# Start-up order of the decoder kernel: placing the second self-attention pair's preparation, the first constants and the first residual updates inside the main sequence loop

A Trainium2 kernel in Tile, reviewed for correctness before it was run.

## The reference

~~~python
import numpy as np
import jax
import jax.numpy as jnp
def _softmax(x, axis=-1):
    return jax.nn.softmax(x, axis=axis)
def _gelu(x):
    return jax.nn.gelu(x, approximate=True)
def _silu(x):
    return jax.nn.silu(x)
def _sigmoid(x):
    return jax.nn.sigmoid(x)
def _layernorm(x, axis=-1, eps=1e-05):
    m = jnp.mean(x, axis=axis, keepdims=True)
    v = jnp.var(x, axis=axis, keepdims=True)
    return (x - m) / jnp.sqrt(v + eps)
def _scatter_add(tgt, idx, src, axis=0):
    return tgt.at[idx].add(src)
def _segment_sum(src, seg, n):
    return jax.ops.segment_sum(src, seg, n)
kernel_name = 'mk_decoder_preln_d1_seqx_r8_994773'
def setup_inputs(seed: int=0):
    np.random.seed(seed)
    _w = jnp.asarray
    def _rec_inputs():
        import jax
        import jax.numpy as jnp
        _rk = jax.random.key(seed)
        x = -0.0002928 + 1 * jax.random.normal(jax.random.fold_in(_rk, 1), (32, 128, 128), jnp.float32)
        _lenS = 128 - jax.random.randint(jax.random.fold_in(_rk, 7), (32,), 0, max(1, 128 // 4) + 1, jnp.int32)
        _lenS2 = 128 - jax.random.randint(jax.random.fold_in(_rk, 8), (32,), 0, max(1, 128 // 4) + 1, jnp.int32)
        _ctx_1024P = jax.random.normal(jax.random.fold_in(_rk, 11), (32, 16, 128), jnp.float32)
        _ctx_1024c = jax.random.dirichlet(jax.random.fold_in(_rk, 511), 0.3 * jnp.ones((16,), jnp.float32), (32, 128))
        _ctx_1024t = jnp.einsum('bsk,bkd->bsd', _ctx_1024c, _ctx_1024P)
        _ctx_1024t = _ctx_1024t * jax.lax.rsqrt(jnp.mean(jnp.square(_ctx_1024t)) + 1e-12) * 0.953939
        ctx_1024 = -1.39393e-06 + 0.999914 * (_ctx_1024t + 0.3 * jax.random.normal(jax.random.fold_in(_rk, 611), (32, 128, 128), jnp.float32))
        return (x, ctx_1024)
    x, ctx_1024 = _rec_inputs()
    def _L0_attn_setup():
        import jax, jax.numpy as jnp
        import numpy as np
        N_HEAD = 16
        WINDOW = 128
        CAUSAL = False
        def _window_attention(x, w_in, b_in, w_out, b_out):
            B, T, D = x.shape
            H = N_HEAD
            hd = D // H
            scale = 1.0 / jnp.sqrt(jnp.float32(hd))
            qkv = jnp.einsum('btd,ed->bte', x, w_in) + b_in
            q, k, v = jnp.split(qkv, 3, axis=-1)
            q = q.reshape(B, T, H, hd).transpose(0, 2, 1, 3)
            k = k.reshape(B, T, H, hd).transpose(0, 2, 1, 3)
            v = v.reshape(B, T, H, hd).transpose(0, 2, 1, 3)
            scores = jnp.einsum('bhqd,bhkd->bhqk', q, k) * scale
            idx = jnp.arange(T)
            diff = idx[:, None] - idx[None, :]
            if CAUSAL:
                allowed = (diff >= 0) & (diff <= WINDOW)
            else:
                allowed = jnp.abs(diff) <= WINDOW
            NEG = jnp.float32(-1e+30)
            scores = jnp.where(allowed[None, None, :, :], scores, NEG)
            attn = jax.nn.softmax(scores, axis=-1)
            ctx = jnp.einsum('bhqk,bhkd->bhqd', attn, v)
            ctx = ctx.transpose(0, 2, 1, 3).reshape(B, T, D)
            out = jnp.einsum('btd,ed->bte', ctx, w_out) + b_out
            return x + out
        key = jax.random.key(seed)
        ks = jax.random.split(key, 5)
        B, T, D = (1, 512, 128)
        x = jax.random.normal(ks[0], (B, T, D), dtype=jnp.float32)
        w_in = jax.random.normal(ks[1], (3 * D, D), dtype=jnp.float32) * 0.02
        b_in = jax.random.normal(ks[2], (3 * D,), dtype=jnp.float32) * 0.02
        w_out = jax.random.normal(ks[3], (D, D), dtype=jnp.float32) * 0.02
        b_out = jax.random.normal(ks[4], (D,), dtype=jnp.float32) * 0.02
        return {'x': x, 'w_in': w_in, 'b_in': b_in, 'w_out': w_out, 'b_out': b_out}
    _L0_attn_all = _L0_attn_setup()
    _L0_attn_in = {k: v for k, v in _L0_attn_all.items() if k in ('w_in', 'b_in', 'w_out', 'b_out')}
    del _L0_attn_all
    def _L0_xattn_setup():
        import jax, jax.numpy as jnp
        import numpy as np
        B, L, DIM = (2, 256, 128)
        H, DH, W = (16, 64, 32)
        ROPE_BASE = 10000.0
        def _rope(x):
            l, d = (x.shape[1], x.shape[3])
            freqs = 1.0 / ROPE_BASE ** (jnp.arange(0, d, 2, dtype=jnp.float32) / d)
            ang = jnp.arange(l, dtype=jnp.float32)[:, None] * freqs[None, :]
            cos = jnp.cos(ang)[None, :, None, :].astype(x.dtype)
            sin = jnp.sin(ang)[None, :, None, :].astype(x.dtype)
            xe, xo = (x[..., 0::2], x[..., 1::2])
            ye = xe * cos - xo * sin
            yo = xe * sin + xo * cos
            return jnp.stack([ye, yo], axis=-1).reshape(x.shape)
        key = jax.random.key(seed)
        ks = jax.random.split(key, 7)
        sh = (B, L, DIM)
        return {'q': jax.random.normal(ks[0], sh, jnp.float32), 'k': jax.random.normal(ks[1], sh, jnp.float32), 'v': jax.random.normal(ks[2], sh, jnp.float32), 'wq': jax.random.normal(ks[3], (H * DH, DIM), jnp.float32) * 0.02, 'wk': jax.random.normal(ks[4], (H * DH, DIM), jnp.float32) * 0.02, 'wv': jax.random.normal(ks[5], (H * DH, DIM), jnp.float32) * 0.02, 'wo': jax.random.normal(ks[6], (DIM, H * DH), jnp.float32) * 0.02}
    _L0_xattn_all = _L0_xattn_setup()
    _L0_xattn_in = {k: v for k, v in _L0_xattn_all.items() if k in ('wq', 'wk', 'wv', 'wo')}
    del _L0_xattn_all
    def _L0_ffn_setup():
        import jax, jax.numpy as jnp
        import numpy as np
        B, T, C, H, E = (1, 32, 128, 256, 8)
        STD = 0.02
        key = jax.random.key(seed)
        ks = jax.random.split(key, 8)
        f32 = jnp.float32
        return {'x': jax.random.normal(ks[0], (B, T, C), f32), 'up': jax.random.normal(ks[1], (E, H, C), f32) * STD, 'gate': jax.random.normal(ks[2], (E, H, C), f32) * STD, 'down': jax.random.normal(ks[3], (E, C, H), f32) * STD, 'router': jax.random.normal(ks[4], (E, C), f32) * STD, 'w_up_s': jax.random.normal(ks[5], (H, C), f32) * STD, 'w_gate_s': jax.random.normal(ks[6], (H, C), f32) * STD, 'w_down_s': jax.random.normal(ks[7], (C, H), f32) * STD}
    _L0_ffn_all = _L0_ffn_setup()
    _L0_ffn_in = {k: v for k, v in _L0_ffn_all.items() if k in ('up', 'gate', 'down', 'router', 'w_up_s', 'w_gate_s', 'w_down_s')}
    del _L0_ffn_all
    return {'x': x, 'ctx_1024': ctx_1024, 'L0_attn_w_in': _L0_attn_in['w_in'], 'L0_attn_b_in': _L0_attn_in['b_in'], 'L0_attn_w_out': _L0_attn_in['w_out'], 'L0_attn_b_out': _L0_attn_in['b_out'], 'L0_xattn_wq': _L0_xattn_in['wq'], 'L0_xattn_wk': _L0_xattn_in['wk'], 'L0_xattn_wv': _L0_xattn_in['wv'], 'L0_xattn_wo': _L0_xattn_in['wo'], 'L0_ffn_up': _L0_ffn_in['up'], 'L0_ffn_gate': _L0_ffn_in['gate'], 'L0_ffn_down': _L0_ffn_in['down'], 'L0_ffn_router': _L0_ffn_in['router'], 'L0_ffn_w_up_s': _L0_ffn_in['w_up_s'], 'L0_ffn_w_gate_s': _L0_ffn_in['w_gate_s'], 'L0_ffn_w_down_s': _L0_ffn_in['w_down_s']}
def reference(x, ctx_1024, L0_attn_w_in, L0_attn_b_in, L0_attn_w_out, L0_attn_b_out, L0_xattn_wq, L0_xattn_wk, L0_xattn_wv, L0_xattn_wo, L0_ffn_up, L0_ffn_gate, L0_ffn_down, L0_ffn_router, L0_ffn_w_up_s, L0_ffn_w_gate_s, L0_ffn_w_down_s):
    import jax
    import jax.numpy as jnp
    def _L0_attn_ref(x, w_in, b_in, w_out, b_out):
        import jax, jax.numpy as jnp
        import numpy as np
        N_HEAD = 16
        WINDOW = 128
        CAUSAL = False
        def _window_attention(x, w_in, b_in, w_out, b_out):
            B, T, D = x.shape
            H = N_HEAD
            hd = D // H
            scale = 1.0 / jnp.sqrt(jnp.float32(hd))
            qkv = jnp.einsum('btd,ed->bte', x, w_in) + b_in
            q, k, v = jnp.split(qkv, 3, axis=-1)
            q = q.reshape(B, T, H, hd).transpose(0, 2, 1, 3)
            k = k.reshape(B, T, H, hd).transpose(0, 2, 1, 3)
            v = v.reshape(B, T, H, hd).transpose(0, 2, 1, 3)
            scores = jnp.einsum('bhqd,bhkd->bhqk', q, k) * scale
            idx = jnp.arange(T)
            diff = idx[:, None] - idx[None, :]
            if CAUSAL:
                allowed = (diff >= 0) & (diff <= WINDOW)
            else:
                allowed = jnp.abs(diff) <= WINDOW
            NEG = jnp.float32(-1e+30)
            scores = jnp.where(allowed[None, None, :, :], scores, NEG)
            attn = jax.nn.softmax(scores, axis=-1)
            ctx = jnp.einsum('bhqk,bhkd->bhqd', attn, v)
            ctx = ctx.transpose(0, 2, 1, 3).reshape(B, T, D)
            out = jnp.einsum('btd,ed->bte', ctx, w_out) + b_out
            return x + out
        return _window_attention(x, w_in, b_in, w_out, b_out)
    def _L0_xattn_ref(q, k, v, wq, wk, wv, wo):
        import jax, jax.numpy as jnp
        import numpy as np
        B, L, DIM = (2, 256, 128)
        H, DH, W = (16, 64, 32)
        ROPE_BASE = 10000.0
        def _rope(x):
            l, d = (x.shape[1], x.shape[3])
            freqs = 1.0 / ROPE_BASE ** (jnp.arange(0, d, 2, dtype=jnp.float32) / d)
            ang = jnp.arange(l, dtype=jnp.float32)[:, None] * freqs[None, :]
            cos = jnp.cos(ang)[None, :, None, :].astype(x.dtype)
            sin = jnp.sin(ang)[None, :, None, :].astype(x.dtype)
            xe, xo = (x[..., 0::2], x[..., 1::2])
            ye = xe * cos - xo * sin
            yo = xe * sin + xo * cos
            return jnp.stack([ye, yo], axis=-1).reshape(x.shape)
        b, l, _ = q.shape
        qh = (q @ wq.T).reshape(b, l, H, DH)
        kh = (k @ wk.T).reshape(b, l, H, DH)
        vh = (v @ wv.T).reshape(b, l, H, DH).transpose(0, 2, 1, 3)
        qh = _rope(qh).transpose(0, 2, 1, 3)
        kh = _rope(kh).transpose(0, 2, 1, 3)
        scores = jnp.einsum('bhqd,bhkd->bhqk', qh, kh) * DH ** (-0.5)
        i = jnp.arange(l)[:, None]
        j = jnp.arange(l)[None, :]
        window_mask = (j <= i) & (j >= i - W)
        scores = jnp.where(window_mask, scores, -1e+30)
        probs = jax.nn.softmax(scores, axis=-1)
        out = jnp.einsum('bhqk,bhkd->bhqd', probs, vh)
        out = out.transpose(0, 2, 1, 3).reshape(b, l, H * DH)
        return out @ wo.T
    def _L0_ffn_ref(x, up, gate, down, router, w_up_s, w_gate_s, w_down_s):
        import jax, jax.numpy as jnp
        import numpy as np
        B, T, C, H, E = (1, 32, 128, 256, 8)
        STD = 0.02
        b, t, c = x.shape
        x_ = x.reshape(b * t, c)
        logits = x_ @ router.T
        idx = jnp.argmax(logits, axis=-1)
        onehot = jax.nn.one_hot(idx, router.shape[0], dtype=x.dtype)
        u = jnp.einsum('bc,ehc->ebh', x_, up)
        g = jnp.einsum('bc,ehc->ebh', x_, gate)
        h = jax.nn.silu(g) * u
        ye = jnp.einsum('ebh,ech->ebc', h, down)
        y = jnp.einsum('ebc,be->bc', ye, onehot)
        ys = jax.nn.silu(x_ @ w_gate_s.T) * (x_ @ w_up_s.T) @ w_down_s.T
        return (y + ys).reshape(b, t, c)
    x = x + _L0_attn_ref(_layernorm(x, axis=-1), L0_attn_w_in, L0_attn_b_in, L0_attn_w_out, L0_attn_b_out)
    x = x + _L0_xattn_ref(_layernorm(x, axis=-1), ctx_1024, ctx_1024, L0_xattn_wq, L0_xattn_wk, L0_xattn_wv, L0_xattn_wo)
    x = x + _L0_ffn_ref(_layernorm(x, axis=-1), L0_ffn_up, L0_ffn_gate, L0_ffn_down, L0_ffn_router, L0_ffn_w_up_s, L0_ffn_w_gate_s, L0_ffn_w_down_s)
    return x
_drawn_inputs = setup_inputs
def setup_inputs(seed=0):
    import zlib
    import numpy as np
    out = dict(_drawn_inputs(seed))
    spreads = {}
    factors = {'L0_attn_w_in': 8.0,
     'L0_attn_b_in': 8.0,
     'L0_attn_w_out': 8.0,
     'L0_attn_b_out': 5.525,
     'L0_xattn_wq': 8.0,
     'L0_xattn_wk': 8.0,
     'L0_ffn_up': 8.0,
     'L0_ffn_gate': 8.0,
     'L0_ffn_down': 8.0,
     'L0_ffn_router': 8.0,
     'L0_ffn_w_up_s': 8.0,
     'L0_ffn_w_gate_s': 8.0,
     'L0_ffn_w_down_s': 8.0}
    for name, (base, spread) in spreads.items():
        noise = np.random.default_rng([zlib.crc32(name.encode()), seed]).standard_normal(out[name].shape)
        drawn = base * np.exp(spread * noise) if base else spread * noise
        out[name] = jnp.asarray(drawn.astype(out[name].dtype))
    for name, factor in factors.items():
        out[name] = (out[name] * factor).astype(out[name].dtype)
    return out
~~~

## The kernel before

This version passed the check below.

~~~python
from contextlib import ExitStack
import concourse.bass as bass
import concourse.tile as tile
from concourse import mybir
from concourse._compat import with_exitstack
from concourse.masks import make_identity
F32 = mybir.dt.float32
BF16 = mybir.dt.bfloat16
I32 = mybir.dt.int32
AF = mybir.ActivationFunctionType
ALU = mybir.AluOpType
AX = mybir.AxisListType
PSUM = bass.MemoryType.PSUM
P = 128
B = 32
T = 128
D = 128
NH = 16
NG = 4
HD1 = 8
HD2 = 64
VW = 16
E2 = NH * HD2
WINDOW = 32
NE = 8
FF = 256
CB = 4
NCH = B // CB
CT = CB * T
HB = 2
HT = HB * T
MASK_POOL = (0, 2)
MASK_DVE = (1, 3)
LEAD = 8
FILLS = 2
EPS = 1e-5
NEG = -1e30
ROW = 2 * D + 1
NBLK = B * T // P + NE - 1
ROWS = NE * B * T + (NBLK + 1) * P
@with_exitstack
def decoder_kernel(
    ctx: ExitStack,
    tc: tile.TileContext,
    x: bass.AP,
    ctxT: bass.AP,
    wq1: bass.AP,
    wk1: bass.AP,
    wv1: bass.AP,
    bqk1: bass.AP,
    bv1: bass.AP,
    wo1: bass.AP,
    bo1: bass.AP,
    wq2: bass.AP,
    wk2: bass.AP,
    wv2: bass.AP,
    wo2: bass.AP,
    rope: bass.AP,
    select: bass.AP,
    up: bass.AP,
    down: bass.AP,
    shared_e: bass.AP,
    router: bass.AP,
    out: bass.AP,
):
    nc = tc.nc
    out_rows = out.rearrange("b t d -> (b t) d")
    const = ctx.enter_context(tc.tile_pool(name="const", bufs=1))
    big = ctx.enter_context(tc.tile_pool(name="big", bufs=2))
    work = ctx.enter_context(tc.tile_pool(name="work", bufs=2))
    small = ctx.enter_context(tc.tile_pool(name="small", bufs=4))
    ps_b = ctx.enter_context(tc.tile_pool(name="ps_b", bufs=4, space=PSUM))
    dram = ctx.enter_context(tc.tile_pool(name="dram", bufs=1, space=bass.MemoryType.DRAM))
    scores = ctx.enter_context(ExitStack())
    ps_q = scores.enter_context(tc.tile_pool(name="ps_q", bufs=1, space=PSUM))
    E = mybir.EngineType
    ctx.enter_context(tc.manual_schedule(engines={E.PE, E.DVE, E.Activation, E.SP, E.Pool}))
    def bank(name):
        return ps_b.tile([P, 512], F32, tag="bank", name=name)
    def quad(name):
        return ps_q.tile([P, NG, 512], F32, tag="quad", name=name)
    def follow(this, name, reason):
        tc.add_manual_dep(
            this.ins, name,
            mybir.DependencyInfo(mybir.DependencyClass.Sync, mybir.DependencyReason.DATA),
            reason=reason,
        )
    x_all = const.tile([P, B, D], F32, name="x_all")
    def load(src, shape, name, eng):
        t = const.tile(shape, F32, name=name)
        eng.dma_start(out=t, in_=src)
        return t
    def load_x(c):
        bs = slice(c * CB, (c + 1) * CB)
        nc.sync.dma_start(out=x_all[:, bs, :], in_=x[bs].rearrange("b t d -> t b d"))
    for h in range(CB // HB):
        bs = slice(h * HB, (h + 1) * HB)
        nc.sync.dma_start(out=x_all[:, bs, :], in_=x[bs].rearrange("b t d -> t b d"))
    wq1_sb = load(wq1, [P, P], "wq1_sb", nc.scalar)
    wk1_sb = load(wk1, [P, P], "wk1_sb", nc.scalar)
    bqk1_sb = load(bqk1, [P, 2], "bqk1_sb", nc.scalar)
    sel_sb = load(select, [P, 2, NG], "sel_sb", nc.scalar)
    wv1_sb = load(wv1, [P, D], "wv1_sb", nc.sync)
    wo1_sb = load(wo1, [P, D], "wo1_sb", nc.sync)
    bv1_sb = load(bv1, [P, 1], "bv1_sb", nc.sync)
    bo1_sb = load(bo1.partition_broadcast(P), [P, D], "bo1_sb", nc.sync)
    load_x(1)
    rope_sb = load(rope, [P, 2, 3, T], "rope_sb", nc.sync)
    wk2_sb = load(wk2, [P, NG, 2, P], "wk2_sb", nc.sync)
    wq2_sb = load(wq2, [P, NG, 2, P], "wq2_sb", nc.sync)
    wv2_sb = load(wv2, [P, E2], "wv2_sb", nc.sync)
    wo2_sb = load(wo2, [P, E2 // P, D], "wo2_sb", nc.sync)
    for c in range(2, NCH):
        load_x(c)
    router_sb = load(router, [P, NE], "router_sb", nc.sync)
    s_all = load(shared_e, [P, 2 * FF + FF // P * D], "shared_sb", nc.sync)
    s_up = s_all[:, : 2 * FF].rearrange("p (w f) -> p w f", w=2)
    s_down = s_all[:, 2 * FF :].rearrange("p (f d) -> p f d", f=FF // P)
    mhalf = const.tile([P, CB], F32, name="mhalf")
    nc.gpsimd.memset(mhalf, -0.5)
    ident = const.tile([P, P], F32, name="ident")
    make_identity(nc, ident)
    ident_h = const.tile([P, P], BF16, name="ident_h")
    maxima = [const.tile([P, NG, 32], BF16, name=f"max{n}") for n in range(2)]
    for t in maxima:
        nc.gpsimd.memset(t, 0.0)
    parts = const.tile([P, NG, P], BF16, name="parts")
    ones_pad = const.tile([P, NG, 32], F32, name="ones_pad")
    arena = const.tile([P, 6 * 1024], F32, name="arena")
    m1 = [
        arena[:, n * 2048 : (n + 1) * 2048].rearrange("p (w j t) -> p w j t", w=2, j=NG)
        for n in range(2)
    ]
    v1 = [
        arena[:, (4 + n) * 1024 : (5 + n) * 1024].rearrange("p (i d) -> p i d", i=HB)
        for n in range(2)
    ]
    w_up = arena[:, : 4 * 1024].rearrange("p (e u f) -> p e u f", e=NE, u=2)
    w_down = arena[:, 4 * 1024 :].rearrange("p (e f d) -> p e f d", e=NE, f=FF // P)
    mask = const.tile([P, NG, T], BF16, name="mask")
    mask_t = const.tile([P, NG, T], BF16, name="mask_t")
    ones = const.tile([P, P], BF16, name="ones")
    rank = const.tile([P, NE], F32, name="rank")
    earlier = const.tile([P, P], BF16, name="earlier")
    first_row = const.tile([P, NE], F32, name="first_row")
    place = const.tile([P, B], I32, name="place")
    token = const.tile([P, B + 1], I32, name="token")
    seen = const.tile([P, NE], BF16, name="seen")
    number_of = const.tile([P, 1], F32, name="number_of")
    sums = [const.tile([P, 2 * NE], F32, name=f"sums{n}") for n in range(4)]
    blank = work.tile([P, 2, ROW], F32, tag="row", name="blank", bufs=4)
    bo_sb = const.tile([P, D], F32, name="bo_sb")
    for t in v1:
        nc.gpsimd.memset(t[:, :, : (NH + 1) * VW], 1.0)
    nc.gpsimd.memset(ones_pad, 0.0)
    for j in range(NG):
        nc.gpsimd.memset(ones_pad[:, j, j * HD1 : (j + 1) * HD1], 1.0)
    def output_bias():
        pb = bank("pb")
        nc.tensor.matmul(pb[:, :D], bv_rep, wo1_sb, start=True, stop=True)
        nc.vector.tensor_tensor(bo_sb, pb[:, :D], bo1_sb, ALU.add)
    def constants_mask(n):
        m, sign = ((mask, 1), (mask_t, -1))[n]
        pattern = [[32, NG], [-1, T]]
        part = m[:32]
        nc.gpsimd.memset(part, 0.0)
        for base, s in ((0, sign), (WINDOW, -sign)):
            nc.gpsimd.affine_select(
                out=part, in_=part, compare_op=ALU.is_ge, fill=NEG, base=base,
                pattern=[[step * s, size] for step, size in pattern], channel_multiplier=s,
            )
        for r in range(1, NG):
            nc.sync.dma_start(out=m[32 * r : 32 * r + 32], in_=part)
    def constants_routing():
        nc.gpsimd.memset(ones, 1.0)
        for t, pattern, base in ((rank, [[-1, NE]], NE), (first_row, [[B * T, NE]], 0)):
            nc.gpsimd.iota(t, pattern=pattern, base=base, channel_multiplier=0,
                           allow_small_or_imprecise_dtypes=True)
        nc.gpsimd.memset(seen, 0.0)
        nc.gpsimd.memset(earlier, 1.0)
        nc.gpsimd.affine_select(
            out=earlier, in_=earlier, compare_op=ALU.is_gt, fill=0.0,
            base=0, pattern=[[1, P]], channel_multiplier=-1,
        )
        nc.gpsimd.iota(number_of, pattern=[[0, 1]], base=0, channel_multiplier=1,
                       allow_small_or_imprecise_dtypes=True)
        for t in sums:
            nc.gpsimd.memset(t[:, :NE], 0.0)
        nc.gpsimd.iota(token, pattern=[[T, B + 1]], base=0, channel_multiplier=1)
    def constants_blank():
        nc.gpsimd.memset(blank, 0.0)
        nc.vector.tensor_copy(
            blank[:, :, 2 * D :].bitcast(I32).rearrange("p r o -> p (r o)"),
            token[:, B :].to_broadcast([P, 2]),
        )
    rows_in = dram.tile([ROWS, ROW], F32, name="rows_in")
    blanks = list(range(0, ROWS, 2 * P))
    def fill_rows(behind):
        for _ in range(min(FILLS, len(blanks))):
            r0 = blanks.pop(0)
            write = nc.sync.dma_start(
                out=rows_in[r0 : r0 + 2 * P].rearrange("(p r) d -> p r d", p=P), in_=blank
            )
            follow(write, behind.ins.name, "in parts")
    mvs = {}
    def stats(kind, b):
        st = small.tile([P, 6], F32, tag="stats", name=f"stats_{kind}{b}")
        nc.vector.bn_stats(out=st, in_=x_all[:, b, :])
        if (kind, b // 2) not in mvs:
            mvs[kind, b // 2] = small.tile(
                [P, 2, 2], F32, tag=f"mv_{kind}", name=f"mv_{kind}{b // 2}", bufs=8
            )
        nc.vector.bn_aggr(out=mvs[kind, b // 2][:, b % 2, :], in_=st)
    def normed(kind, bs, xn, eng=None):
        for n in range(0, len(bs), 2):
            name, size = f"{kind}{bs[n]}", min(2, len(bs) - n)
            mv = mvs[kind, bs[n] // 2][:, bs[n] % 2 :, :]
            rstd = small.tile([P, 2], F32, tag="rstd", name=f"rstd_{name}")
            nc.gpsimd.tensor_scalar(
                rstd[:, :size], mv[:, :size, 1:2].rearrange("p b o -> p (b o)"), EPS, None, ALU.add
            )
            nc.gpsimd.tensor_tensor(rstd[:, :size], rstd[:, :size], mhalf[:, :size], ALU.pow)
            for i in range(size):
                (eng or nc.gpsimd).tensor_scalar(
                    xn[:, n + i, :], x_all[:, bs[n + i], :], mv[:, i, 0:1], rstd[:, i : i + 1],
                    ALU.subtract, ALU.mult,
                )
    def turned(kind, bs, xn):
        name = f"{kind}{bs[0]}"
        pt = bank(f"pxn_{name}")
        for i in range(len(bs)):
            nc.tensor.transpose(pt[:, i * T : (i + 1) * T], xn[i // 2][:, i % 2, :D], ident)
        xnT = work.tile([P, len(bs) * T], F32, tag=f"xnT_{kind}", name=f"xnT_{name}")
        nc.scalar.copy(xnT, pt[:, : len(bs) * T])
        return xnT
    def prep_self(h):
        name = f"s{h}"
        st = {"v": v1[h % 2], "bs": [h * HB + i for i in range(HB)]}
        bs = st["bs"]
        def norm():
            st["xn"] = work.tile([P, HB, D], F32, tag="xn", name=f"xn_{name}")
            for b in bs:
                stats("s", b)
            normed("s", bs, st["xn"], nc.vector if h < 2 else None)
        def turn():
            st["xnT"] = turned("s", bs, [st["xn"]])
        def keep():
            xs = x_all[:, bs[0] : bs[0] + HB, :]
            nc.gpsimd.tensor_tensor(xs, xs, st["xn"], ALU.add)
            nc.gpsimd.tensor_tensor(
                xs, xs, bo_sb[:, None, :].to_broadcast([P, HB, D]), ALU.add
            )
        def project():
            pp = bank(f"pqk_{name}")
            for which, w in ((1, wk1_sb), (0, wq1_sb)):
                nc.tensor.matmul(
                    pp[:, which * HT : (which + 1) * HT], w, st["xnT"], start=True, stop=True
                )
            for which, scale in ((1, 1.0), (0, HD1**-0.5)):
                key = "qk"[which]
                t = big.tile([P, HT], F32, tag=f"{key}1", name=f"{key}1_{name}")
                nc.scalar.activation(
                    t, pp[:, which * HT : (which + 1) * HT], AF.Identity,
                    bias=bqk1_sb[:, which : which + 1], scale=scale,
                )
                st[key], st[f"{key}m"] = t, m1[h % 2][:, which]
        def masked(which, j):
            key = "qk"[which]
            t, to, one = st[key], st[f"{key}m"][:, j, :], sel_sb[:, 0, j : j + 1]
            if h == 0 and j == MASK_POOL[1]:
                nc.scalar.activation(to, t, AF.Copy, scale=one)
            elif j in MASK_POOL:
                nc.gpsimd.tensor_scalar(to, t, one, None, ALU.mult)
            elif h < LEAD // HB and j in MASK_DVE:
                nc.vector.tensor_scalar(to, t, one, None, ALU.mult)
            else:
                nc.scalar.activation(to, t, AF.Copy, scale=one)
        def masks(which):
            for j in range(NG):
                masked(which, j)
        def values():
            pp = bank(f"pv_{name}")
            for i in range(HB):
                nc.tensor.matmul(
                    pp[:, i * D : (i + 1) * D], st["xnT"][:, i * T : (i + 1) * T], wv1_sb,
                    start=True, stop=True,
                )
            to = st["v"][:, :, : NH * VW].rearrange("p i (h c) -> p i h c", h=NH)
            nc.scalar.copy(
                to[:, :, :, :HD1], pp[:, : HB * D].rearrange("p (i h d) -> p i h d", i=HB, h=NH)
            )
        return st, [norm, turn, keep, project, lambda: masks(1), lambda: masks(0), values]
    def prep_cross(h):
        name = f"c{h}"
        st = {"bs": [h * HB + i for i in range(HB)]}
        bs = st["bs"]
        def fetch():
            st["mem"] = work.tile([P, HT], F32, tag="mem", name=f"mem_{name}", bufs=3)
            nc.sync.dma_start(out=st["mem"], in_=ctxT[:, h * HT : (h + 1) * HT])
        def norm():
            st["xn"] = work.tile([P, HB, D], F32, tag="xn_c", name=f"xn_{name}")
            normed("c", bs, st["xn"], nc.vector if h == 0 else None)
        def turn():
            st["xnT"] = turned("c", bs, [st["xn"]])
        def rotate(which, g):
            key = "qk"[which]
            if g == 0:
                st[key] = big.tile([P, NG, 2, HT], F32, tag=key, name=f"{key}2_{name}", bufs=3)
            w, src = ((wq2_sb, st.get("xnT")), (wk2_sb, st["mem"]))[which]
            tag = f"{name}_{which}_{g}"
            ps = bank(f"pr_{tag}")
            for m in range(2):
                nc.tensor.matmul(
                    ps[:, m * HT : (m + 1) * HT], w[:, g, m, :], src, start=True, stop=True
                )
            ps = ps.rearrange("p (m b t) -> p m b t", m=2, b=HB)
            cs, sc = (
                rope_sb[:, which, m : m + 2, None, :].to_broadcast([P, 2, HB, T])
                for m in range(2)
            )
            t = st[key][:, g].rearrange("p m (b t) -> p m b t", b=HB)
            u = work.tile([P, 2, HB, T], F32, tag="rope", name=f"rope_{tag}")
            nc.vector.tensor_tensor(t, ps, cs, ALU.mult)
            nc.vector.tensor_tensor(u, ps, sc, ALU.mult)
            nc.gpsimd.tensor_tensor(t[:, 0], t[:, 0], t[:, 1], ALU.subtract)
            nc.gpsimd.tensor_tensor(t[:, 1], u[:, 0], u[:, 1], ALU.add)
        def values(i, half):
            if "v" not in st:
                st["v"] = big.tile([P, HB, E2], F32, tag="v", name=f"v2_{name}")
            hs = slice(half * 512, (half + 1) * 512)
            pp = bank(f"pv_{name}_{i}_{half}")
            nc.tensor.matmul(
                pp, st["mem"][:, i * T : (i + 1) * T], wv2_sb[:, hs], start=True, stop=True
            )
            nc.scalar.copy(st["v"][:, i, hs], pp)
        k, q = ([lambda which=which, g=g: rotate(which, g) for g in range(NG)] for which in (1, 0))
        v = [lambda i=i, half=half: values(i, half) for i in range(HB) for half in range(2)]
        return st, fetch, k, [norm, turn, *q], v
    GROUPS = [slice(32 * r, 32 * r + 32) for r in range(NG)]
    class Sequence:
        def __init__(self, kind, b, i, st):
            self.kind, self.b, self.i, self.st = kind, b, i, st
            self.name = f"{kind}{b}"
            self.cols = slice(i * T, (i + 1) * T)
        def products(self, ps, a, b):
            st, cols = self.st, self.cols
            if self.kind == "self":
                for r, rows in enumerate(GROUPS):
                    nc.tensor.matmul(
                        ps[:, r, :].rearrange("p (j t) -> p j t", j=NG),
                        st[a][rows, cols], st[f"{b}m"][rows, :, cols],
                        start=True, stop=(a == "q"),
                    )
                return
            m = mask if a == "q" else mask_t
            for n, to in enumerate(GROUPS):
                for r, rows in enumerate(GROUPS):
                    nc.tensor.matmul(
                        ps[to, r, :].rearrange("p (j t) -> p j t", j=NG),
                        ident_h[rows, rows], m[rows, n, None, :].to_broadcast([32, NG, T]),
                        start=True, stop=False,
                    )
            for g in range(NG):
                for par in range(2):
                    for r, rows in enumerate(GROUPS):
                        nc.tensor.matmul(
                            ps[:, r, g * T : (g + 1) * T],
                            st[a][rows, g, par, cols], st[b][rows, g, par, cols],
                            start=False, stop=(a == "q" and g == NG - 1 and par == 1),
                        )
        def maxima(self):
            ps = quad(f"s_{self.name}")
            self.products(ps, "q", "k")
            nm = small.tile([P, NG, NG], F32, tag="nm", name=f"nm_{self.name}")
            found = nc.vector.tensor_reduce(
                nm, ps.rearrange("p r (j t) -> p r j t", j=NG), AX.X, ALU.max, negate=True
            )
            self.nm = maxima[number[self.kind, self.b] % 2]
            hi, mid, lo = (self.nm[:, :, m * NG : (m + 1) * NG] for m in range(3))
            rest = small.tile([P, NG, NG], F32, tag="nm1", name=f"nm1_{self.name}")
            nc.gpsimd.tensor_copy(hi, nm)
            nc.gpsimd.tensor_tensor(rest, nm, hi, ALU.subtract)
            nc.gpsimd.tensor_copy(mid, rest)
            nc.gpsimd.tensor_tensor(lo, rest, mid, ALU.subtract)
            return found
        def turn_maxima(self):
            pt = bank(f"nmT_{self.name}")[:, : T // 2].bitcast(BF16)
            nc.tensor.transpose(pt, self.nm.rearrange("p r c -> p (r c)"), ident_h)
            self.nmT = work.tile([P, T], BF16, tag="nmT", name=f"nmT_{self.name}")
            return nc.scalar.copy(self.nmT, pt)
        def weights(self):
            ps = quad(f"t_{self.name}")
            self.products(ps, "k", "q")
            for j in range(NG):
                for r, rows in enumerate(GROUPS):
                    nc.tensor.matmul(
                        ps[:, r, j * T : (j + 1) * T], parts[rows, j, :], self.nmT[rows],
                        start=False, stop=(j == NG - 1),
                    )
            self.p = work.tile([P, NG, NG, T], F32, tag="p", name=f"p_{self.name}", bufs=1)
            return nc.scalar.activation(
                self.p.rearrange("p r j t -> p (r j t)"), ps.rearrange("p r c -> p (r c)"), AF.Exp
            )
        def mix(self):
            v, p = self.st["v"], self.p
            if self.kind == "self":
                po = bank(f"o_{self.name}")
                for j in range(NG):
                    for r, rows in enumerate(GROUPS):
                        at = (NG * r + j) * VW
                        nc.tensor.matmul(
                            po[rows, j * T : (j + 1) * T], v[:, self.i, at : at + 32],
                            p[:, r, j, :], start=True, stop=True,
                        )
                tt = small.tile([P, NG, NG, 32], F32, tag="tt", name=f"tt_{self.name}", bufs=1)
                nc.vector.transpose(tt.rearrange("p j n c -> p (j n c)"), po)
                rc = small.tile([P, NG, NG], F32, tag="rc", name=f"rc_{self.name}")
                nc.vector.reciprocal(rc, tt[:, :, :, HD1])
                cx = small.tile([P, NG, NG, HD1], F32, tag="cx", name=f"cx_{self.name}", bufs=1)
                nc.vector.tensor_tensor(
                    cx.rearrange("p n j d -> p j n d"), tt[:, :, :, :HD1],
                    rc[:, :, :, None].to_broadcast([P, NG, NG, HD1]), ALU.mult,
                )
                self.ctx = small.tile([P, 1, T], F32, tag="ctx_s", name=f"ctx_{self.name}", bufs=2)
                nc.vector.transpose(self.ctx[:, 0, :], cx.rearrange("p n j d -> p (n j d)"))
                return
            self.sums()
            self.ctx = work.tile([P, 2 * NG, T], F32, tag="ctx", name=f"ctx_{self.name}")
            for pair in range(2):
                po = bank(f"o_{self.name}_{pair}")
                for half in range(2):
                    for k in range(2):
                        g = 2 * pair + k
                        for r, rows in enumerate(GROUPS):
                            at = (NG * g + r) * HD2 + 32 * half
                            nc.tensor.matmul(
                                po[rows, (2 * half + k) * T : (2 * half + k + 1) * T],
                                v[:, self.i, at : at + 32], p[:, r, g, :], start=True, stop=True,
                            )
                nc.vector.tensor_tensor(
                    self.ctx.rearrange("p (h g) t -> p h g t", h=2)[:, :, 2 * pair : 2 * pair + 2],
                    po.rearrange("p (h g t) -> p h g t", h=2, g=2),
                    self.rs.rearrange("p (g t) -> p g t", g=NG)[:, None, 2 * pair : 2 * pair + 2]
                    .to_broadcast([P, 2, 2, T]),
                    ALU.mult,
                )
        def sums(self):
            pd = bank(f"d_{self.name}")[:, :T]
            for g in range(NG):
                for r, rows in enumerate(GROUPS):
                    nc.tensor.matmul(
                        pd[rows], ones_pad[:, g, :], self.p[:, r, g, :],
                        start=(g == 0), stop=(g == NG - 1),
                    )
            tt = small.tile([P, NG, NG, HD1], F32, tag="cx", name=f"tt_{self.name}", bufs=1)
            nc.vector.transpose(tt.rearrange("p n g c -> p (n g c)"), pd)
            rc = small.tile([P, NG, NG], F32, tag="rc", name=f"rc_{self.name}")
            nc.vector.reciprocal(rc.rearrange("p g n -> p n g"), tt[:, :, :, 0])
            self.rs = work.tile([P, NG * T], F32, tag="rs", name=f"rs_{self.name}")
            nc.vector.transpose(
                self.rs.rearrange("p (n t) -> p n t", t=32),
                rc.rearrange("p g n -> p (g n)")[:, :, None].to_broadcast([P, NG * NG, 32]),
            )
        def project(self):
            po = bank(f"y_{self.name}")
            n, w = (1, wo1_sb[:, None, :]) if self.kind == "self" else (2 * NG, wo2_sb)
            for j in range(n):
                nc.tensor.matmul(
                    po[:, :D], self.ctx[:, j, :], w[:, j, :], start=(j == 0), stop=(j == n - 1)
                )
            xs = x_all[:, self.b, :]
            done = nc.vector.tensor_tensor(xs, po[:, :D], xs, ALU.add)
            stats("c" if self.kind == "self" else "f", self.b)
            return done
    sent = []
    between = const.tile([1, 1], F32, name="between")
    def apart(write, group, before):
        tc.declare_no_dep(write.ins, group=group, reason="no row is written twice")
        tc.add_to_no_dep_group(group, write.ins)
        before.append(write.ins.name)
        nc.gpsimd.memset(between, 0.0)
    def prep_experts(bs, eng=None):
        name = f"f{bs[0]}"
        st = {}
        CB, CT = len(bs), len(bs) * T
        mine = slice(bs[0], bs[0] + CB)
        def norm():
            st["rows"] = []
            for n in range(0, CB, 2):
                pair = bs[n : n + 2]
                row = work.tile([P, 2, ROW], F32, tag="row", name=f"row_f{pair[0]}", bufs=4)
                normed("f", pair, row[:, :, :D], eng)
                nc.gpsimd.tensor_copy(
                    row[:, : len(pair), 2 * D :].bitcast(I32).rearrange("p b o -> p (b o)"),
                    token[:, pair[0] : pair[-1] + 1],
                )
                st["rows"].append(row)
        def turn():
            st["xnT"] = turned("f", bs, st["rows"])
        def choose():
            pl = bank(f"pl_{name}")
            for i in range(CB):
                nc.tensor.matmul(
                    pl[:, i * NE : (i + 1) * NE], st["xnT"][:, i * T : (i + 1) * T], router_sb,
                    start=True, stop=True,
                )
            lg = pl[:, : CB * NE].rearrange("p (b e) -> p b e", b=CB)
            top = small.tile([P, CB], F32, tag="top", name=f"top_{name}")
            nc.vector.tensor_reduce(top, lg, AX.X, ALU.max)
            eq = small.tile([P, CB, NE], F32, tag="eq", name=f"eq_{name}")
            nc.vector.tensor_tensor(
                eq, lg, top[:, :, None].to_broadcast([P, CB, NE]), ALU.is_equal
            )
            nc.vector.tensor_tensor(
                eq, eq, rank[:, None, :].to_broadcast([P, CB, NE]), ALU.mult
            )
            first = small.tile([P, CB], F32, tag="first", name=f"first_{name}")
            nc.vector.tensor_reduce(first, eq, AX.X, ALU.max)
            oh = small.tile([P, CB, NE], BF16, tag="oh", name=f"oh_{name}")
            nc.vector.tensor_tensor(
                oh, eq, first[:, :, None].to_broadcast([P, CB, NE]), ALU.is_equal
            )
            before = small.tile([P, CB, NE], BF16, tag="before", name=f"before_{name}")
            nc.gpsimd.tensor_copy(before[:, 0, :], seen)
            for i in range(1, CB):
                nc.gpsimd.tensor_tensor(
                    before[:, i, :], before[:, i - 1, :], oh[:, i - 1, :], ALU.add
                )
            nc.gpsimd.tensor_tensor(seen, before[:, CB - 1, :], oh[:, CB - 1, :], ALU.add)
            st["oh"], st["before"] = oh, before
        def rank_rows():
            oh, before = st["oh"], st["before"]
            pr = bank(f"pr_{name}")
            nc.tensor.matmul(
                pr[:, : CB * NE], earlier, oh.rearrange("p b e -> p (b e)"), start=True, stop=False
            )
            nc.tensor.matmul(
                pr[:, : CB * NE], ones, before.rearrange("p b e -> p (b e)"), start=False, stop=True
            )
            row = small.tile([P, CB, NE], F32, tag="where", name=f"where_{name}")
            nc.vector.tensor_tensor(
                row, pr[:, : CB * NE].rearrange("p (b e) -> p b e", b=CB),
                first_row[:, None, :].to_broadcast([P, CB, NE]), ALU.add,
            )
            nc.vector.tensor_tensor(row, row, oh, ALU.mult)
            at = small.tile([P, CB], F32, tag="at", name=f"at_{name}")
            nc.vector.tensor_reduce(at, row, AX.X, ALU.add)
            nc.vector.tensor_copy(place[:, mine], at)
        def hidden(f):
            if f == 0:
                st["h"] = work.tile([P, FF // P, CT], F32, tag="h", name=f"h_{name}", bufs=1)
            fs = slice(f * P, (f + 1) * P)
            pg = bank(f"pg_{name}_{f}")
            nc.tensor.matmul(pg[:, :CT], s_up[:, 0, fs], st["xnT"], start=True, stop=True)
            pu = bank(f"pu_{name}_{f}")
            nc.tensor.matmul(pu[:, :CT], s_up[:, 1, fs], st["xnT"], start=True, stop=True)
            sg = work.tile([P, CT], F32, tag="rs", name=f"sg_{name}_{f}")
            nc.scalar.activation(sg, pg[:, :CT], AF.Silu)
            nc.vector.tensor_tensor(st["h"][:, f, :], pu[:, :CT], sg, ALU.mult)
        def shared():
            py = bank(f"py_{name}")
            for i in range(CB):
                for f in range(FF // P):
                    nc.tensor.matmul(
                        py[:, i * D : (i + 1) * D], st["h"][:, f, i * T : (i + 1) * T],
                        s_down[:, f, :], start=(f == 0), stop=(f == FF // P - 1),
                    )
            py = py[:, :CT].rearrange("p (b d) -> p b d", b=CB)
            for row, n in zip(st["rows"], range(0, CB, 2)):
                size = min(2, CB - n)
                nc.vector.tensor_tensor(
                    row[:, :size, D : 2 * D], py[:, n : n + size],
                    x_all[:, bs[n] : bs[n] + size, :], ALU.add,
                )
        def send():
            assert not blanks
            for i, b in enumerate(bs):
                apart(
                    nc.gpsimd.indirect_dma_start(
                        out=rows_in, out_offset=bass.IndirectOffsetOnAxis(place[:, b : b + 1], 0),
                        in_=st["rows"][i // 2][:, i % 2, :], in_offset=None,
                    ),
                    "sent", sent,
                )
        return [
            norm, turn, choose, lambda: (hidden(0), hidden(1)), rank_rows, shared, send
        ]
    order = [("self", b) for b in range(LEAD)]
    for b in range(B):
        order.append(("cross", b))
        if b + LEAD < B:
            order.append(("self", b + LEAD))
    number = {s: n for n, s in enumerate(order)}
    plan = {}
    def spread(pieces, first, end):
        for i, piece in enumerate(pieces):
            plan.setdefault(int(3 * (first + i * (end - first) / len(pieces))), []).append(piece)
    state = {}
    for h in range(B // HB):
        state["self", h], pieces = prep_self(h)
        if h == 0:
            now = pieces
        else:
            if h == 1:
                ahead = pieces[0]
            end = number["self", h * HB]
            first = number["self", (h - 2) * HB + 1] + 2 if h > 1 else 0
            before = number["self", (h - 1) * HB]
            if h > 1:
                spread(pieces[:1], before - 1, before)
            spread(pieces[1:3], max(1 / 3, before), before + 2 / 3)
            spread(pieces[3:], max(first, end - 3, before + 2 / 3), end)
    for h in range(B // HB):
        state["cross", h], fetch, k, q, values = prep_cross(h)
        end = number["cross", h * HB]
        spread([fetch], max(0, end - 8), end)
        ready = number["self", h * HB + 1] + 4
        first = number["cross", (h - 3) * HB + 1] + 3 if h > 2 else 0
        if ready < end - 4:
            pieces = [q[0], k[0], k[1], q[1], k[2], q[2], k[3], *q[3:]]
            spread(pieces, max(first, end - 7, ready), end)
        else:
            spread(k, max(first, end - 4), end - 1)
            spread(q, max(first, ready - 2 / 3), end)
        spread(values, max(0, number["cross", (h - 2) * HB + 1] + 3 if h > 1 else end - 1), end + 2)
    for c in range(NCH - 1):
        first = number["cross", c * CB + CB - 1] + 4
        spread(
            prep_experts([c * CB + i for i in range(CB)]), first, min(first + 8, len(order) + 2)
        )
    last = [prep_experts([B - 4, B - 3]), prep_experts([B - 2, B - 1], nc.vector)]
    spread(last[0][:4], number["cross", B - 3] + 4, len(order) + 3)
    plan.setdefault(3 * (len(order) + 2) + 1, []).insert(0, last[1][0])
    late = [
        lambda: constants_mask(0), lambda: constants_mask(1), constants_routing, constants_blank
    ]
    for i, make in enumerate(late):
        plan.setdefault(3 * (1 + i) + 2, []).append(make)
    now[0]()
    nc.vector.tensor_scalar(bqk1_sb[:, 0:1], bqk1_sb[:, 0:1], HD1**-0.5, None, ALU.mult)
    for piece in (now[1], now[3], now[4], now[5], now[6], ahead):
        piece()
    bv_rep = const.tile([P, P], F32, name="bv_rep")
    nc.vector.tensor_copy(bv_rep, bv1_sb.to_broadcast([P, P]))
    nc.vector.tensor_copy(ident_h, ident)
    nc.vector.tensor_copy(parts, sel_sb[:, 1, :, None].to_broadcast([P, NG, P]))
    plan.setdefault(0, []).insert(0, output_bias)
    plan[0].insert(1, now[2])
    seqs = []
    for n in range(len(order) + 3):
        if n < len(order):
            kind, b = order[n]
            seqs.append(Sequence(kind, b, b % HB, state[kind, b // HB]))
        marks = []
        def at(m):
            return seqs[m] if 0 <= m < len(seqs) else None
        def fill(k):
            for piece in plan.pop(3 * n + k, []):
                piece()
        if n < len(order):
            marks.append(at(n).maxima())
        if s := at(n - 2):
            s.mix()
        fill(0)
        if n <= len(order) and (s := at(n - 1)):
            marks.append(s.turn_maxima())
            marks.append(s.weights())
        if s := at(n - 3):
            marks.append(s.project())
        fill(1)
        fill(2)
        for behind in marks if n > len(late) else ():
            fill_rows(behind)
        if n == number["self", B - 1] + 4:
            nc.sync.dma_start(out=w_up, in_=up)
            nc.sync.dma_start(out=w_down, in_=down)
    assert not plan and not blanks
    for half, n in ((0, 4), (1, 1), (0, 5), (1, 2), (0, 6), (1, 3), (1, 4), (1, 5), (1, 6)):
        last[half][n]()
    blocks = const.tile([P, 2], I32, name="blocks")
    pc = bank("pc")
    nc.tensor.matmul(pc[:, :NE], ones, seen, start=True, stop=True)
    need = sums[0][:, NE:]
    nc.vector.tensor_scalar(
        need, pc[:, :NE], 1.0 / P, 0.5 - 0.5 / P, ALU.mult, ALU.add
    )
    nc.vector.tensor_scalar(need, need, 2.0**23, 2.0**23, ALU.add, ALU.subtract)
    for n in range(3):
        nc.vector.tensor_tensor(
            sums[n + 1][:, NE:], sums[n][:, NE:], sums[n][:, NE - 2**n : 2 * NE - 2**n], ALU.add
        )
    past = small.tile([P, NE], F32, name="past", bufs=1)
    nc.vector.tensor_scalar(past, sums[3][:, NE:], number_of[:, 0:1], None, ALU.is_le)
    expert = small.tile([P, 1], F32, name="expert", bufs=1)
    nc.vector.tensor_reduce(expert, past, AX.X, ALU.add)
    nc.vector.tensor_tensor(past, past, need, ALU.mult)
    start = small.tile([P, 1], F32, name="start", bufs=1)
    nc.vector.tensor_reduce(start, past, AX.X, ALU.add)
    nc.vector.tensor_scalar(blocks[:, 0:1], expert, float(NE - 1), None, ALU.min)
    nc.vector.tensor_scalar(
        start, start, number_of[:, 0:1], -float(P), ALU.subtract, ALU.mult
    )
    nc.vector.tensor_scalar(expert, expert, float(B * T), None, ALU.mult)
    nc.vector.tensor_tensor(blocks[:, 1:2], start, expert, ALU.add)
    RB = 7
    held = {}
    def block_rows(n):
        m = n // RB
        if m not in held:
            tag = "qk"[m % 2]
            held[m] = big.tile([P, RB, ROW], F32, tag=tag, name=f"xb_{m}", bufs=3)
        return held[m][:, n % RB, :]
    scores.close()
    ps_r = ctx.enter_context(tc.tile_pool(name="ps_r", bufs=2, space=PSUM))
    done = []
    class Block:
        def __init__(self, n):
            self.n = n
        def load(self):
            n = self.n
            row = nc.sync.value_load(blocks[n : n + 1, 1:2], min_val=0, max_val=ROWS - P)
            self.xb = block_rows(n)
            read = nc.sync.dma_start(out=self.xb, in_=rows_in[bass.ds(row, P), :])
            for name in sent:
                follow(read, name, "any row may be the write's")
        def turn(self):
            n = self.n
            pt = ps_r.tile([P, P], F32, tag="xbt", name=f"xbt_{n}")
            nc.tensor.transpose(pt, self.xb[:, :D], ident)
            self.xbT = work.tile([P, P], F32, tag="yb", name=f"xbT_{n}", bufs=3)
            nc.vector.tensor_copy(self.xbT, pt)
        def hidden(self):
            n = self.n
            self.e = nc.tensor.value_load(blocks[n : n + 1, 0:1], min_val=0, max_val=NE - 1)
            self.pu = bank(f"pu_{n}")
            nc.tensor.matmul(
                self.pu, self.xbT, w_up[:, bass.ds(self.e, 1)].rearrange("p o u f -> p (o u f)"),
                start=True, stop=True,
            )
            self.sg = work.tile([P, FF], F32, tag="xn", name=f"sg_{n}")
            nc.scalar.activation(self.sg, self.pu[:, :FF], AF.Silu)
        def gate(self):
            self.h = work.tile([P, FF], F32, tag="xn_c", name=f"hb_{self.n}")
            nc.vector.tensor_tensor(self.h, self.pu[:, FF:], self.sg, ALU.mult)
        def turn_hidden(self):
            n = self.n
            ph = ps_r.tile([P, FF], F32, tag="ph", name=f"ph_{n}")
            for f in range(FF // P):
                nc.tensor.transpose(
                    ph[:, f * P : (f + 1) * P], self.h[:, f * P : (f + 1) * P], ident
                )
            self.hT = work.tile([P, FF], F32, tag="xnT_s", name=f"hT_{n}")
            nc.scalar.copy(self.hT, ph)
        def result(self):
            n = self.n
            py = bank(f"pyb_{n}")[:, :D]
            for f in range(FF // P):
                nc.tensor.matmul(
                    py, self.hT[:, f * P : (f + 1) * P],
                    w_down[:, bass.ds(self.e, 1), f, :].rearrange("p o d -> p (o d)"),
                    start=(f == 0), stop=(f == FF // P - 1),
                )
            nc.vector.tensor_tensor(
                self.xb[:, :D], py, self.xb[:, D : 2 * D], ALU.add
            )
            apart(
                nc.gpsimd.indirect_dma_start(
                    out=out_rows,
                    out_offset=bass.IndirectOffsetOnAxis(self.xb[:, 2 * D :].bitcast(I32), 0),
                    in_=self.xb[:, :D], in_offset=None, bounds_check=B * T - 1, oob_is_err=False,
                ),
                "done", done,
            )
    work_list = [Block(n) for n in range(NBLK)]
    for block in work_list:
        block.load()
    work_list[0].turn()
    for n in range(NBLK + 2):
        if n < NBLK:
            work_list[n].hidden()
        if n + 1 < NBLK:
            work_list[n + 1].turn()
        if n >= 2:
            work_list[n - 2].result()
        if 1 <= n <= NBLK:
            work_list[n - 1].turn_hidden()
        if n < NBLK:
            work_list[n].gate()
def _arranged(v):
    import numpy as np
    v = {k: np.asarray(a) for k, a in v.items()}
    f = np.float32
    def pairs(w):
        return w.reshape(NG, NG, HD2 // 2, 2, D).transpose(4, 0, 3, 1, 2).reshape(D, NG, 2, P)
    w_in, b_in = v["L0_attn_w_in"], v["L0_attn_b_in"]
    rows = np.arange(P)[:, None] % 32
    select = np.stack(
        [rows // HD1 == np.arange(NG), (rows < 3 * NG) & (rows % NG == np.arange(NG))], axis=1
    ).astype(f)
    freqs = (1.0 / f(10000.0) ** (np.arange(0, HD2, 2, dtype=f) / f(HD2))).astype(f)
    ang = (np.arange(T, dtype=f)[:, None] * freqs[None, :]).astype(f)
    cos, sin = (np.tile(t(ang).astype(f).T, (NG, 1)) for t in (np.cos, np.sin))
    scale = f(HD2**-0.5)
    arrays = {
        "x": v["x"],
        "ctxT": v["ctx_1024"].reshape(B * T, D).T,
        "wq1": w_in[:D].T,
        "wk1": w_in[D : 2 * D].T,
        "wv1": w_in[2 * D :].T,
        "bqk1": b_in[: 2 * D].reshape(2, D).T,
        "bv1": b_in[2 * D :, None],
        "wo1": v["L0_attn_w_out"].T,
        "bo1": v["L0_attn_b_out"],
        "wq2": pairs(v["L0_xattn_wq"]),
        "wk2": pairs(v["L0_xattn_wk"]),
        "wv2": v["L0_xattn_wv"].T,
        "wo2": v["L0_xattn_wo"].T.reshape(NG, NG, 2, 32, D).transpose(1, 3, 2, 0, 4)
        .reshape(P, E2 // P, D),
        "rope": np.stack(
            [np.stack([c, s, c], axis=1) for c, s in ((cos * scale, sin * scale), (cos, sin))],
            axis=1,
        ),
        "select": select,
        "up": np.stack([v["L0_ffn_gate"], v["L0_ffn_up"]], axis=1).transpose(3, 0, 1, 2),
        "down": v["L0_ffn_down"].reshape(NE, D, FF // P, P).transpose(3, 0, 2, 1),
        "shared": np.concatenate(
            [
                v["L0_ffn_w_gate_s"].T,
                v["L0_ffn_w_up_s"].T,
                v["L0_ffn_w_down_s"].reshape(D, FF // P, P).transpose(2, 1, 0).reshape(P, -1),
            ],
            axis=1,
        ),
        "router": v["L0_ffn_router"].T,
    }
    return {k: np.ascontiguousarray(a) for k, a in arrays.items()}
def kernel(**inputs):
    import concourse.bacc as bacc
    from concourse.bass_utils import run_bass_kernel_spmd
    nc = bacc.Bacc("TRN2", target_bir_lowering=False, num_devices=1)
    arrays, args = {}, []
    for name, a in _arranged(inputs).items():
        arrays[f"in_{name}_dram"] = a
        args.append(
            nc.dram_tensor(
                f"in_{name}_dram", a.shape, mybir.dt.from_np(a.dtype), kind="ExternalInput"
            ).ap()
        )
    args.append(nc.dram_tensor("out_0_dram", (B, T, D), F32, kind="ExternalOutput").ap())
    with tile.TileContext(nc) as tc:
        decoder_kernel(tc, *args)
    r = run_bass_kernel_spmd(nc, [arrays], core_ids=[0])
    return r.results[0]["out_0_dram"]
~~~

## The change

The change shortens the prologue, so that the first sequence's scores start as soon as the first pair of batches has been normalised, projected and masked. Work that the first scores do not need moves into numbered slots of the first two loop steps: the identity copy, `parts`, `bv_rep`, the output bias, the first pair's residual update and the whole preparation of the second pair. The scaling of the query bias moves into `project` for the first pair, next to its use. From the third pair on, the plan is spread as before.

~~~diff
--- before.py
+++ after.py
@@ -149,8 +149,9 @@
     number_of = const.tile([P, 1], F32, name="number_of")
     sums = [const.tile([P, 2 * NE], F32, name=f"sums{n}") for n in range(4)]
     blank = work.tile([P, 2, ROW], F32, tag="row", name="blank", bufs=4)
     bo_sb = const.tile([P, D], F32, name="bo_sb")
+    bv_rep = const.tile([P, P], F32, name="bv_rep")
     for t in v1:
         nc.gpsimd.memset(t[:, :, : (NH + 1) * VW], 1.0)
     nc.gpsimd.memset(ones_pad, 0.0)
     for j in range(NG):
@@ -250,8 +251,12 @@
             nc.gpsimd.tensor_tensor(
                 xs, xs, bo_sb[:, None, :].to_broadcast([P, HB, D]), ALU.add
             )
         def project():
+            if h == 0:
+                nc.vector.tensor_scalar(
+                    bqk1_sb[:, 0:1], bqk1_sb[:, 0:1], HD1**-0.5, None, ALU.mult
+                )
             pp = bank(f"pqk_{name}")
             for which, w in ((1, wk1_sb), (0, wq1_sb)):
                 nc.tensor.matmul(
                     pp[:, which * HT : (which + 1) * HT], w, st["xnT"], start=True, stop=True
@@ -601,14 +606,14 @@
         if h == 0:
             now = pieces
         else:
             if h == 1:
-                ahead = pieces[0]
+                ahead = pieces
+                continue
             end = number["self", h * HB]
             first = number["self", (h - 2) * HB + 1] + 2 if h > 1 else 0
             before = number["self", (h - 1) * HB]
-            if h > 1:
-                spread(pieces[:1], before - 1, before)
+            spread(pieces[:1], before - 1, before)
             spread(pieces[1:3], max(1 / 3, before), before + 2 / 3)
             spread(pieces[3:], max(first, end - 3, before + 2 / 3), end)
     for h in range(B // HB):
         state["cross", h], fetch, k, q, values = prep_cross(h)
@@ -635,18 +640,19 @@
         lambda: constants_mask(0), lambda: constants_mask(1), constants_routing, constants_blank
     ]
     for i, make in enumerate(late):
         plan.setdefault(3 * (1 + i) + 2, []).append(make)
-    now[0]()
-    nc.vector.tensor_scalar(bqk1_sb[:, 0:1], bqk1_sb[:, 0:1], HD1**-0.5, None, ALU.mult)
-    for piece in (now[1], now[3], now[4], now[5], now[6], ahead):
-        piece()
-    bv_rep = const.tile([P, P], F32, name="bv_rep")
-    nc.vector.tensor_copy(bv_rep, bv1_sb.to_broadcast([P, P]))
-    nc.vector.tensor_copy(ident_h, ident)
-    nc.vector.tensor_copy(parts, sel_sb[:, 1, :, None].to_broadcast([P, NG, P]))
-    plan.setdefault(0, []).insert(0, output_bias)
-    plan[0].insert(1, now[2])
+    for n in (0, 1, 3, 4, 5, 6):
+        now[n]()
+    def constants_first():
+        nc.vector.tensor_copy(ident_h, ident)
+        nc.vector.tensor_copy(parts, sel_sb[:, 1, :, None].to_broadcast([P, NG, P]))
+        nc.vector.tensor_copy(bv_rep, bv1_sb.to_broadcast([P, P]))
+    for place_in, pieces in (
+        (0, [ahead[0], constants_first]), (3, [ahead[1]]), (4, [output_bias, now[2], ahead[3]]),
+        (5, [ahead[4], ahead[5], ahead[6], ahead[2]]),
+    ):
+        plan.setdefault(place_in, [])[:0] = pieces
     seqs = []
     for n in range(len(order) + 3):
         if n < len(order):
             kind, b = order[n]
~~~

## The check

The check is the build for the chip, then a run in the instruction-level simulator with its race detector on. The run must end, and the outputs must be finite and agree with the reference within bounds. The ways it can end:

A. it passes
B. a data race: two accesses to the same memory (SBUF, PSUM or DRAM) that nothing orders, a PSUM bank conflict among them
C. a semaphore race: a wait that different increments can meet, or an increment or clear that is not ordered with a wait and can change what the wait sees
D. deadlock or hang: instructions wait on each other for ever, whether the build finds the cycle, the simulator stops, or the run times out
E. NaN or inf turns up in an output or on the way
F. wrong values: finite, but they differ from the reference by more than the check allows
G. a read of memory that was never written or still holds another tile's data, or an access out of bounds
H. the build refuses the kernel: no space, an operand or instruction that the hardware rules do not allow, or a check of the builder such as low-precision accumulation
I. the chip stops the program with an error

## The review, before the run

All five engines are under `manual_schedule`, so each runs in code order and the plan keys fix that order. Key 3n+k means step n, `fill(k)`. Dependencies through data always point backwards. One thing a reorder can break is slot reuse: a new tile's first write must not precede, in code order on the same engine, the last access of the tile whose slot it needs.

**Checked and safe**
- `bqk1_sb` scaling: DVE writes it inside `project` for `h == 0`, before the ScalarE activation reads it, and only once.
- `ident_h` and `parts`: written in `constants_first` at key 0; first read by `turn_maxima` and `weights` at step 1.
- `bv_rep`: written at key 0, read by `output_bias` at key 4. `bo_sb` is written there just before `now[2]` reads it.
- Second pair: `turn` at key 3, `project` at 4, masks and `values` at 5. The first use is `maxima` for self 2 at step 2.
- `x_all`: both `keep` calls run in step 1. The first `project` of a sequence that adds to `x_all` is at step 3, and norm statistics were taken earlier.
- `xnT_s` (2 slots): the first pair's last reader is `now[6]` in the prologue. `q1`/`k1` are doubled. Each `bank` tile in step 1 is evacuated right after its matmuls.
- `m1` and `v1` alternate by `h % 2`; pairs 0 and 1 do not collide.
- The arithmetic and operand shapes are unchanged.

**The place that deserves least trust: tag `xn`**
The tile is `work.tile([P, HB, D], F32, tag="xn", ...)`. It has no `bufs` override, and `work` has `bufs=2`. Each pair's tile is written in `norm`, read in `turn`, and read last in `keep`: `nc.gpsimd.tensor_tensor(xs, xs, st["xn"], ALU.add)`.

Before the change:
- `xn_s0` and `xn_s1` were written in the prologue.
- `keep` for pair 0 was in `plan[0]`.
- `keep` for pair 1 was at key 1, from `spread(pieces[1:3], 1/3, 2/3)`.
- `norm` for pair 2 was at key 3. Both slots had their last readers behind them by then.

After the change:
- `xn_s0` is written in the prologue and `xn_s1` at key 0.
- For h = 2, `before = number["self", 2] = 2`, so `spread(pieces[:1], before - 1, before)` still gives int(3·1) = key 3.
- The front insertion makes `plan[3]` start with `ahead[1]`, followed by that `norm`.
- `keep` for pair 0 (`now[2]`) is now at key 4, and `keep` for pair 1 (`ahead[2]`) is the last inserted piece of key 5.

So at key 3 a third `xn` tile is first written while both slots belong to tiles with readers still to come. For h = 2 the `eng` argument is `None`, so the write is a GpSimd `tensor_scalar`. Both `keep` calls are on GpSimd too, later in the same queue. The write waits for the release of `xn_s0`; that release waits for `now[2]`; `now[2]` stands behind the write. Freeing `xn_s1` is no way out, since its `keep` is later still. No other engine can break this cycle, and the fixed Pool order stops the scheduler from hoisting `keep`.

The build should report the slot deadlock, before any simulation. A third `xn` buffer would remove this cycle, as would moving pair 2's `norm` behind both `keep` calls; the first `keep` alone would also free enough for it. Nothing in the diff does any of these.

Numerics and races cannot come first, because the kernel would not finish building.

Chances: A 7%, B 1%, C 1%, D 86%, E 0.5%, F 1%, G 2%, H 1%, I 0.5%.

Forecast: D

## The result

The version deadlocked.

~~~text
DeadlockException: Deadlock detected!
Tile xn_s2_243 (needed by I-254, InstTensorScalarPtr from kernel.py::225) is waiting for a slot of tag 'xn' of pool 'work' (bufs=2); all of that tag's slots are held by xn_s0_158, xn_s1_208.
If the tiles on a line above must be live at the same time, raise bufs= for their tag or give some of them another tag.
  line 856, in kernel: with tile.TileContext(nc) as tc:
~~~

## The repair

A later version passed the same check. Against the failing version:

~~~diff
--- before.py
+++ after.py
@@ -643,13 +643,11 @@
         plan.setdefault(3 * (1 + i) + 2, []).append(make)
     for n in (0, 1, 3, 4, 5, 6):
         now[n]()
-    def constants_first():
-        nc.vector.tensor_copy(ident_h, ident)
-        nc.vector.tensor_copy(parts, sel_sb[:, 1, :, None].to_broadcast([P, NG, P]))
-        nc.vector.tensor_copy(bv_rep, bv1_sb.to_broadcast([P, P]))
+    nc.vector.tensor_copy(bv_rep, bv1_sb.to_broadcast([P, P]))
+    nc.vector.tensor_copy(parts, sel_sb[:, 1, :, None].to_broadcast([P, NG, P]))
     for place_in, pieces in (
-        (0, [ahead[0], constants_first]), (3, [ahead[1]]), (4, [output_bias, now[2], ahead[3]]),
-        (5, [ahead[4], ahead[5], ahead[6], ahead[2]]),
+        (0, [output_bias, now[2], ahead[0], lambda: nc.vector.tensor_copy(ident_h, ident)]),
+        (3, [ahead[1]]), (4, [ahead[3]]), (5, [ahead[4], ahead[5], ahead[6], ahead[2]]),
     ):
         plan.setdefault(place_in, [])[:0] = pieces
     seqs = []
~~~

## Why

The fault is one slot too few for tag `xn` at one point in the code order. `st["xn"] = work.tile([P, HB, D], F32, tag="xn", name=f"xn_{name}")` sets no `bufs`, and `work` has `bufs=2`. A pair's `xn` tile is written in `norm`, read by the transposes in `turn`, and read last in `keep`, by `nc.gpsimd.tensor_tensor(xs, xs, st["xn"], ALU.add)`. Its slot is free only after `keep`.

Keys 3n, 3n+1 and 3n+2 are run by `fill(0)`, `fill(1)` and `fill(2)` of step n. In the failing version the `xn` events fall in this code order:

- prologue: `now[0]` writes `xn_s0`, and `now[1]` reads it.
- key 0: `ahead[0]` writes `xn_s1`.
- key 3: `ahead[1]` reads `xn_s1`. Then comes `norm` of pair 2. Here `before = number["self", 2]`, which is 2, so `spread(pieces[:1], before - 1, before)` gives int(3·1) = 3. The insertion `plan.setdefault(place_in, [])[:0] = pieces` only puts pieces in front of it.
- key 4: `now[2]`, the last reader of `xn_s0`.
- key 5: `ahead[2]`, the last reader of `xn_s1`.

So the waiter, the first write of pair 2's tile, comes before both releasing readers. For h = 2 the expression `nc.vector if h < 2 else None` gives `None`, so that write runs on GpSimd. Both `keep` calls are on GpSimd as well.

Under `tc.manual_schedule(...)`, which lists `E.Pool`, the write heads the Pool order. It waits for a slot of `xn_s0` or `xn_s1`, and each slot waits for a `keep` behind the write on the same engine. The message names the three tiles, though not the engine or the `keep` calls: `xn_s2_243` waits, and the slots "are held by xn_s0_158, xn_s1_208".

The earlier kernel had both first tiles written in the prologue, `now[2]` in `plan[0]`, and pair 1's `keep` at key 1. Both releases therefore preceded key 3.

The part of the repair that cures the fault is `now[2]` in the key 0 list: `(0, [output_bias, now[2], ahead[0], ...` The last reader of `xn_s0` is now ahead of pair 2's `norm` in Pool order, so that write finds a free slot. `xn_s1` may stay held until `ahead[2]` at key 5. Pair 3's `norm` is at key 9 (`before` is 4), after that release. This is a real change of order and does not merely silence the check.

Two other lines are companions. `keep` reads `bo_sb`, so `output_bias` moves in front of it. `output_bias` reads `bv_rep`, so the copy into `bv_rep` moves into the prologue. They are needed to keep `now[2]` correct at key 0 and do not themselves free a slot.

Moving the copy into `parts` to the prologue and leaving the `ident_h` copy as a lambda at key 0 have nothing to do with the slots. The keys of `ahead[1]` to `ahead[6]` are unchanged.

The repair was tried only as a whole. Raising `bufs` to 3 for this tag, as the tool suggests, or placing pair 2's `norm` after `now[2]`, should also break the cycle (not run).

## On a chip

The build stopped at the slot deadlock, so this version yields no program for a chip to run. The waiting itself is real and not an artefact of the check: by the code, the Pool write needs a release that comes later in the same engine's order, and the Trainium skill's page "Debugging Trainium Hangs" lists unsatisfiable waits as a cause of kernel hangs. No run on a chip is shown.

## The review in hindsight

The forecast, D, was right, and the review named the tag and the three tiles that the message later showed, and also the engine, which the message does not give. The deciding step was to write down the last reader of each `xn` tile, not only its producer, and then compute the plan keys: "`keep` for pair 0 (`now[2]`) is now at key 4", against `norm` of pair 2 still at "int(3·1) = key 3".

It also checked which engine each party uses. It saw that `None` sends the write to GpSimd, where both `keep` calls wait behind it. Comparing this with the key order of the version that passed showed that the margin had existed there.

Its remark that "the first `keep` alone would also free enough" agrees with the repair, which brings only pair 0's `keep` in front of key 3. The review shows no real flaw in its reasoning.

## What to carry to other kernels

When work is moved later in a fixed order, list every tile it reads last: the move lengthens those tiles' lives, even if each value still arrives in time for its user. For each tag, count how many tiles have been written but not yet read for the last time, and compare the count with `bufs` at every first write. If the new write and the releasing reader sit on the same engine under a manual schedule, the reader has to come first in code. Moving it forward may drag its own inputs along, as `output_bias` and `bv_rep` did here.
